# A change to a kernel

A Trainium2 kernel in raw Bass. Each change is traced through the code before it is run; then its result is given, and at the end why.

## The inputs

The reference program's inputs, by name, type and shape:

~~~text
x: float32 [6250, 256]
src: int32 [200000]
dst: int32 [200000]
L0_gnn_W1: float32 [256, 256]
L0_gnn_att_src1: float32 [4, 64]
L0_gnn_att_dst1: float32 [4, 64]
L0_gnn_b1: float32 [256]
L0_gnn_W2: float32 [256, 256]
L0_gnn_att_src2: float32 [1, 256]
L0_gnn_att_dst2: float32 [1, 256]
L0_gnn_b2: float32 [256]
L0_ffn_gate_w: float32 [256, 8]
L0_ffn_gate_b: float32 [8]
L0_ffn_W1: float32 [8, 256, 512]
L0_ffn_b1: float32 [8, 512]
L0_ffn_W2: float32 [8, 512, 256]
L0_ffn_b2: float32 [8, 256]
~~~

## The kernel

This version passes the check below. Parts that the changes do not touch are left out, as marked.

~~~python
import concourse.bass as bass
from concourse import mybir
from contextlib import ExitStack
F32 = mybir.dt.float32
I32 = mybir.dt.int32
BF16 = mybir.dt.bfloat16
U32 = mybir.dt.uint32
ALU = mybir.AluOpType
ACT = mybir.ActivationFunctionType
AX = mybir.AxisListType
RMAX = bass.bass_isa.ReduceOp.max
P = 128
N = 6250
E = 200000
D = 256
HEADS = 4
HID = 512
EXPERTS = 8
NT = -(-N // P)
LAST = N - (NT - 1) * P
W = 128
G = W // P
WINDOWS = -(-E // W)
WROWS = -(-WINDOWS // 16) * 16
ST = 8
SPLIT = 14
STEPS = -(-(WINDOWS + NT - 1) // (2 * ST)) * 2
# ... lines 28 to 37 left out
    def __init__(self, eng, sem, base=0):
        self.eng, self.sem, self.base, self.n = eng, sem, base, 0
    def then_wait(self, instruction, carrier=None, before=0):
        self.n += 1
        instruction.then_inc(self.sem, 1)
        self.eng.wait_ge(self.sem, self.base + self.n)
        if carrier is not None:
            carrier.after_waits(before)
class Carrier:
    def __init__(self, eng, vector_or_gpsimd, cell, sem):
        self.eng, self.ops, self.cell, self.sem = eng, vector_or_gpsimd, cell, sem
    def after_waits(self, before):
        if not number(before) or before > 0:
            self.eng.wait_ge(self.sem, before)
        self.ops.tensor_tensor(self.cell[:, 1:2], self.cell[:, 0:1], self.cell[:, 0:1], ALU.add).then_inc(self.sem, 1)
def steps(eng, count, body, ways=2, peeled=1):
# ... lines 54 to 56 left out
    with eng.Fori(peeled, tail // ways) as turn:
        for way in range(ways):
            body(turn * ways + way, way, turn)
    for step in range(tail, count):
        body(step, step % ways, step // ways)
def number(step):
    return isinstance(step, int)
def early(step):
    return number(step) and step < 2
def build(nc, x, src, dst, w1, a_src1, a_dst1, b1, w2, a_src2, a_dst2, b2,
          gate_w, gate_b, fw1, fb1, fw2, fb2, out):
    with ExitStack() as ctx:
# ... lines 69 to 73 left out
        keep.col = k("col", [P, P], F32)
        keep.minus_node = k("minus_node", [P, 1], F32)
        keep.bank = [ctx.enter_context(nc.psum_tensor(f"bank{n}", [P, 512], F32)) for n in range(8)]
        keep.acc = k("acc", [P, NT + 1, D + HEADS], F32)
# ... lines 78 to 81 left out
        keep.tile_row = dram("tile_row", [BLOCKS, P], I32)
        keep.table = [dram("table1", [NT * P, D + HEADS], F32), dram("table2", [NT * P, D + 1], F32)]
        keep.mid = dram("mid_x", [NT * P, D], F32)
        keep.sent = dram("sent", [SLOTS, D], F32)
        keep.back = dram("back", [SLOTS, D], F32)
        keep.expert_row = dram("expert_row", [1, P], I32)
        with ExitStack() as edge_ctx:
            eb = keep.within(edge_ctx)
            eb.src_idx = eb.sb("src_idx", [P, ITEMS, G], I32)
            eb.dst_loc = eb.sb("dst_loc", [P, ITEMS, G], F32)
# ... lines 92 to 97 stand in the diff
            weights_phase(nc, keep, eb, 1, w1, a_src1, a_dst1, HEADS)
            project_phase(nc, keep, eb, 1, HEADS, x, None)
            shift_phase(nc, keep, eb, 1, HEADS)
            edge_phase(nc, keep, eb, 1, HEADS)
            weights_phase(nc, keep, eb, 2, w2, a_src2, a_dst2, 1)
            project_phase(nc, keep, eb, 2, 1, None, b1)
            shift_phase(nc, keep, eb, 2, 1)
            edge_phase(nc, keep, eb, 2, 1, clear=keep.sent)
        keep.clear_semaphores()
        with ExitStack() as ffn_ctx:
# ... lines 108 to 121 left out
class Buffers:
# ... lines 123 to 127 left out
    def sb(self, name, shape, dt):
        return self.ctx.enter_context(self.nc.sbuf_tensor(name, shape, dt))
    def sem(self, name):
        self.sems.append(self.nc.alloc_semaphore(name=name))
        return self.sems[-1]
# ... lines 133 to 136 left out
def plan_phase(nc, kp, eb, src, dst):
    main = E // W
    rest = E - main * W
    with ExitStack() as ctx:
        b = kp.within(ctx)
        first = b.sb("first", [WROWS // SPLIT, SPLIT * W], I32)
# ... lines 143 to 180 left out
        rows = WROWS // SPLIT
        with nc.Block() as block:
            @block.gpsimd
            def _(pool):
# ... lines 185 to 197 left out
                for blk in range(BLOCKS):
                    if blk >= 2:
                        pool.wait_ge(val_ready, 2 * (blk - 1))
                    for n, table in enumerate((kp.src_win, kp.dst_win)):
                        pool.indirect_dma_start(raw[:, blk % 2, n, :], None, table,
                                                bass.IndirectOffsetOnAxis(win_i[:, blk:blk + 1], 0)).then_inc(
                                                    raw_in[blk % 2], 16)
            @block.sync
            def _(sp):
# ... lines 207 to 220 left out
                sp.dma_start(first[:, :], kp.dst_win.rearrange("(p a) b -> p (a b)", a=SPLIT)).then_inc(first_in, 16)
# ... lines 222 to 230 left out
                    sp.wait_ge(loc_ready, blk + 1)
                    if blk >= 1:
                        sp.wait_ge(loc_written, 16 * blk)
                    sp.dma_start(kp.loc_row[blk * P:(blk + 1) * P, :], loc16[:, blk % 2, :]).then_inc(loc_written, 16)
                sp.wait_ge(loc_written, 16 * BLOCKS)
            @block.vector
            def _(dve):
                done = Done(dve, dve_done)
                nc.vector.memset(pad_src[:, :], 0).then_inc(pads_ready, 1)
# ... lines 240 to 246 stand in the diff
                dve.wait_ge(const_done, 5)
                done.then_wait(nc.vector.tensor_copy(firstf[:, :], first[:, ::W]))
                done.then_wait(nc.vector.tensor_tensor(
                    below[:, :, :], firstf[:, :].unsqueeze(1).to_broadcast([rows, NT + 1, SPLIT]),
                    low[0:rows, :].unsqueeze(2).to_broadcast([rows, NT + 1, SPLIT]), ALU.is_lt))
                nc.vector.tensor_reduce(count[:, :], below[:, :, :], AX.X, ALU.add).then_inc(count_ready, 1)
                dve.wait_ge(c_ready, 1)
                done.then_wait(nc.vector.tensor_copy(c[:, :], kp.bank[0][:, 0:NT + 1]))
                done.then_wait(nc.vector.tensor_scalar(start[:, :], c[:, 0:NT], -1.0, 0.0, ALU.add, ALU.max))
                done.then_wait(nc.vector.tensor_tensor(length[:, :], c[:, 1:NT + 1], start[:, :], ALU.subtract))
                done.then_wait(nc.vector.tensor_tensor_scan(end[:, :], length[:, :], zero[:, :], 0.0, ALU.add, ALU.add))
                done.then_wait(nc.vector.tensor_tensor(off[:, :], c[:, 1:NT + 1], end[:, :], ALU.subtract))
                item_b = item[:, :].unsqueeze(2).to_broadcast([P, BLOCKS, NT])
                done.then_wait(nc.vector.tensor_tensor(
                    cmp[:, :, :], end[:, :].unsqueeze(1).to_broadcast([P, BLOCKS, NT]), item_b, ALU.is_le))
                done.then_wait(nc.vector.tensor_reduce(tile_f[:, :], cmp[:, :, :], AX.X, ALU.add))
                done.then_wait(nc.vector.tensor_copy(tile_i[:, :], tile_f[:, :]))
                done.then_wait(nc.vector.tensor_single_scalar(low_of[:, :], tile_f[:, :], float(P), ALU.mult))
                done.then_wait(nc.vector.tensor_tensor(
                    cmp[:, :, :], low_of[:, :].unsqueeze(2).to_broadcast([P, BLOCKS, NT]),
                    low[:, 0:NT].unsqueeze(1).to_broadcast([P, BLOCKS, NT]), ALU.is_equal))
                done.then_wait(nc.vector.tensor_tensor(
                    cmp[:, :, :], cmp[:, :, :], off[:, :].unsqueeze(1).to_broadcast([P, BLOCKS, NT]), ALU.mult))
                done.then_wait(nc.vector.tensor_reduce(win_f[:, :], cmp[:, :, :], AX.X, ALU.add))
                done.then_wait(nc.vector.tensor_tensor(win_f[:, :], win_f[:, :], item[:, :], ALU.add))
                done.then_wait(nc.vector.tensor_single_scalar(win_f[:, :], win_f[:, :], float(WROWS - 1), ALU.min))
                nc.vector.tensor_copy(win_i[:, :], win_f[:, :]).then_inc(win_ready, 1)
                for blk in range(BLOCKS):
# ... lines 275 to 278 left out
                    nc.vector.tensor_scalar(val[:, blk % 2, 1, :], raw[:, blk % 2, 1, :], low_of[:, blk:blk + 1],
                                            None, ALU.subtract).then_inc(val_ready, 1)
# ... lines 281 to 285 left out
            def _(pe):
# ... lines 287 to 289 left out
                for blk in range(BLOCKS):
# ... lines 291 to 293 left out
                    for n in range(2):
                        for g in range(G):
                            last = nc.tensor.transpose(kp.bank[1 + 2 * (blk % 2) + n][:, g * P:(g + 1) * P],
                                                       val[:, blk % 2, n, g * P:(g + 1) * P], kp.ident[:, :])
                    last.then_inc(turned, 1)
            @block.scalar
            def _(act):
                for blk in range(BLOCKS):
                    act.wait_ge(turned, blk + 1)
                    few = min(P, ITEMS - blk * P)
                    for n, dest in enumerate((eb.src_idx, eb.dst_loc)):
                        for g in range(G):
                            nc.scalar.copy(dest[:, blk * P:blk * P + few, g],
                                           kp.bank[1 + 2 * (blk % 2) + n][:, g * P:g * P + few]).then_inc(stored, 1)
                act.wait_ge(stored, 2 * G * BLOCKS)
def weights_phase(nc, kp, eb, layer, w, a_src, a_dst, heads):
    per = D // heads
    with ExitStack() as ctx:
# ... lines 312 to 321 left out
        with nc.Block() as block:
# ... lines 323 to 336 left out
            def _(dve):
                nc.vector.memset(a[:, :, :], 0.0).then_inc(zeroed, 1)
                dve.wait_ge(turned, 1)
                for c in range(2):
                    last = nc.vector.tensor_copy(wt[:, c, :], kp.bank[c][:, 0:D])
                last.then_inc(wt_ready, 1)
                dve.wait_ge(product, 1)
                for c in range(2):
                    last = nc.vector.tensor_copy(eb.wx[:, c, D:D + 2 * heads], kp.bank[2 + c][:, 0:2 * heads])
                last.then_inc(copied, 1)
                dve.wait_ge(copied, 1)
            @block.tensor
            def _(pe):
                pe.wait_ge(w_in, 32)
                for c in range(2):
                    for o in range(2):
                        last = nc.tensor.transpose(kp.bank[o][:, c * P:(c + 1) * P], eb.wx[:, c, o * P:(o + 1) * P],
                                                   kp.ident[:, :])
                last.then_inc(turned, 1)
                pe.wait_ge(wt_ready, 1)
                pe.wait_ge(a_in, 16 * 2 * heads * max(1, per // P))
                for c in range(2):
                    for o in range(2):
                        last = nc.tensor.matmul(kp.bank[2 + c][:, 0:2 * heads], wt[:, o, c * P:(c + 1) * P],
                                                a[:, o, :], start=(o == 0), stop=(o == 1))
                last.then_inc(product, 1)
def project_phase(nc, kp, eb, layer, heads, x, bias):
    table = kp.table[layer - 1]
    R = D + heads
    C = D + 2 * heads
    SETS = 4
    with ExitStack() as ctx:
# ... lines 369 to 397 left out
        with nc.Block() as block:
            @block.sync
            def _(sp):
                if bias is not None:
                    sp.dma_start(bias_b[:, :], bias.unsqueeze(0).to_broadcast([P, D])).then_inc(bias_in, 16)
                def load(t, way, turn):
# ... lines 404 to 407 left out
                    else:
                        sp.dma_start(xt[:, way, :], x[bass.ds(t * P, P), :]).then_inc(x_in[way], 16)
# ... lines 410 to 413 left out
            def _(pool):
                def store(t, way, turn):
                    pool.wait_ge(kept, t + 1)
                    pool.dma_start(table[bass.ds(t * P, P), :], kp.acc[:, t, 0:R]).then_inc(table_out, 16)
# ... lines 418 to 420 left out
            def _(dve):
                first = Done(dve, begun_dve)
                second = Done(dve, done_dve)
                met = Carrier(dve, nc.vector, kp.cell[:, 0:2], norm_waits_met)
                def begin_norm(t, way, turn):
                    first.base, first.n = t * 2, 0
                    dve.wait_ge(x_in[way], (turn + 1) * 16)
                    first.then_wait(nc.vector.bn_stats(st[:, way, :], xt[:, way, :]), carrier=met, before=t)
                    first.then_wait(nc.vector.bn_aggr(mv[:, way, :], st[:, way, :]))
                    nc.vector.tensor_single_scalar(rs[:, way, 0:1], mv[:, way, 1:2], 1e-5, ALU.add
                                                   ).then_inc(begun, 1)
                def end_norm(t, way):
# ... lines 433 to 437 left out
                    nc.vector.tensor_scalar(y[:, way, :], xt[:, way, :], mv[:, way, 0:1], rs[:, way, 1:2],
                                            ALU.subtract, ALU.mult).then_inc(y_ready, 1)
                def begin_elu(t, way, turn):
                    first.base, first.n = t, 0
                    o = xt[:, way, :]
                    first.then_wait(nc.vector.tensor_tensor(
# ... lines 444 to 446 left out
                    nc.vector.tensor_tensor(o, o, bias_b[:, :], ALU.add).then_inc(begun, 1)
                def end_elu(t, way):
# ... lines 449 to 451 left out
                    nc.vector.scalar_tensor_tensor(y[:, way, :], neg[:, way, :], -1.0, pos[:, way, :], ALU.add,
                                                   ALU.add).then_inc(y_ready, 1)
# ... lines 454 to 484 left out
            def _(pe):
                def turn_tile(t, way):
# ... lines 487 to 489 left out
                    for c in range(2):
                        last = nc.tensor.transpose(turn_bank[way % 2][:, c * P:(c + 1) * P],
                                                   y[:, way, c * P:(c + 1) * P], kp.ident[:, :])
                    last.then_inc(turned, 1)
                def multiply(t, way):
# ... lines 495 to 497 left out
                    for c in range(2):
                        last = nc.tensor.matmul(prod[way % 2][:, 0:C], yt[:, way % 2, c * P:(c + 1) * P],
                                                eb.wx[:, c, 0:C], start=(c == 0), stop=(c == 1))
                    last.then_inc(product, 1)
# ... lines 502 to 534 left out
def shift_phase(nc, kp, eb, layer, heads):
    H = heads
    R = D + H
    with ExitStack() as ctx:
# ... lines 539 to 541 left out
        spread = b.sb(f"spread_{layer}", [P, HEADS], F32)
# ... lines 543 to 561 left out
        arg_ready = b.sem(f"self_arg_ready_{layer}")
# ... lines 563 to 565 left out
        with nc.Block() as block:
            @block.gpsimd
            def _(pool):
# ... lines 569 to 574 left out
                with pool.If(is_wide > 0):
                    met.after_waits(0)
                    with pool.Fori(0, ITEMS) as i:
                        pool.wait_ge(idx_ready, i + 1)
                        met.after_waits(i + 1)
                        for g in range(G):
                            pool.indirect_dma_start(row[:, g, :], None, kp.table[layer - 1],
                                                    bass.IndirectOffsetOnAxis(idx[:, g:g + 1], 0)).then_inc(row_in, 16)
            @block.scalar
            def _(act):
# ... lines 585 to 590 left out
                act.wait_ge(arg_ready, 1)
                nc.scalar.activation(ws[:, :, 0:H], z[:, :, 0:H], ACT.Exp).then_inc(ws_ready, 1)
            @block.tensor
            def _(pe):
                pe.wait_ge(wide_ready, 1)
                is_wide = pe.value_load(wide[0:1, 0:1], min_val=0, max_val=1)
                with pe.If(is_wide > 0):
                    with pe.Fori(0, ITEMS) as i:
                        pe.wait_ge(cand_ready, i + 1)
                        for g in range(G):
                            for h in range(H):
                                last = nc.tensor.transpose(kp.bank[g][:, h * P:(h + 1) * P], cand[:, g, h, :],
                                                           kp.ident[:, :])
                        last.then_inc(turned, 1)
            @block.vector
            def _(dve):
# ... lines 607 to 609 left out
                done.then_wait(nc.vector.tensor_reduce(ends[:, H:2 * H], full, AX.X, ALU.min))
# ... lines 611 to 616 left out
                done.then_wait(nc.vector.tensor_tensor(spread[:, 0:H], all_ends[:, 0:H], all_ends[:, H:2 * H], ALU.add))
                done.then_wait(nc.vector.tensor_reduce(wide_f[:, :], spread[:, 0:H], AX.X, ALU.max))
# ... lines 619 to 624 left out
                with dve.If(is_wide > 0):
# ... lines 626 to 629 left out
                    with dve.Fori(0, ITEMS) as i:
                        slow.base, slow.n = i * (1 + 2 * G), 0
                        t = dve.value_load(eb.tile_of[0:1, bass.ds(i, 1)], min_val=0, max_val=NT)
                        slow.then_wait(nc.vector.tensor_tensor(
                            pen[:, :, :], kp.col[:, :].unsqueeze(1).to_broadcast([P, G, P]),
                            eb.dst_loc[:, i, :].unsqueeze(2).to_broadcast([P, G, P]), ALU.is_equal))
                        slow.then_wait(nc.vector.tensor_scalar(pen[:, :, :], pen[:, :, :], -1.0, BIG,
                                                               ALU.add, ALU.mult))
                        dve.wait_ge(row_in, (i + 1) * (16 * G))
                        for g in range(G):
                            for h in range(H):
                                last = nc.vector.tensor_scalar(cand[:, g, h, :], pen[:, g, :],
                                                               row[:, g, D + h:D + h + 1], None, ALU.add)
                        last.then_inc(cand_ready, 1)
                        dve.wait_ge(turned, i + 1)
                        for g in range(G):
                            last = nc.vector.tensor_reduce(
                                best[:, g * H:(g + 1) * H],
                                kp.bank[g][:, 0:H * P].rearrange("p (h e) -> p h e", h=H), AX.X, ALU.max)
                            slow.then_wait(last)
# ... lines 650 to 653 left out
                                                ).then_inc(taken, 1)
                        dve.wait_ge(taken, i + 2)
                dve.wait_ge(dve_done, done.n)
                done.then_wait(nc.vector.tensor_copy(eb.du[:, 0:NT, 0:H], d_all))
                done.then_wait(nc.vector.tensor_tensor(z[:, :, 0:H], eb.seg[:, 0:NT, 0:H], d_all, ALU.add))
                done.then_wait(nc.vector.scalar_tensor_tensor(eb.du[:, 0:NT, H:2 * H], z[:, :, 0:H], SLOPE,
                                                              z[:, :, 0:H], ALU.mult, ALU.max))
                done.then_wait(nc.vector.tensor_tensor(z[:, :, 0:H], s_all, d_all, ALU.add))
                done.then_wait(nc.vector.scalar_tensor_tensor(z[:, :, 0:H], z[:, :, 0:H], SLOPE, z[:, :, 0:H],
                                                              ALU.mult, ALU.max))
# ... lines 664 to 669 stand in the diff
                done.then_wait(nc.vector.tensor_tensor(
                    own, own, ws[:, :, 0:H].unsqueeze(3).to_broadcast([P, NT, H, D // H]), ALU.mult))
def edge_phase(nc, kp, eb, layer, heads, clear=None):
    H = heads
# ... lines 674 to 687 stand in the diff
        idx_ready = b.sem(f"idx_ready_{layer}")
        rows_in = [b.sem(f"rows_in{j}_{layer}") for j in range(SETS)]
        hit_ready = b.sem(f"hit_ready_{layer}")
        loc_in = [b.sem(f"loc_in{j}_{layer}") for j in range(2)]
        gap_ready = b.sem(f"gap_ready_{layer}")
        hit_t_ready = b.sem(f"hit_t_ready_{layer}")
        spread = b.sem(f"du_spread_{layer}")
        arg_done = b.sem(f"arg_dve_done_{layer}")
        arg_ready = b.sem(f"arg_ready_{layer}")
        bounded = b.sem(f"arg_bounded_{layer}")
        weight_ready = b.sem(f"weight_ready_{layer}")
        scaled = b.sem(f"rows_scaled_{layer}")
# ... lines 700 to 707 stand in the diff
        sent_zeroed = b.sem(f"sent_zeroed_{layer}")
        with nc.Block() as block:
            @block.sync
            def _(sp):
                if clear is not None:
                    sp.wait_ge(zeros_ready, 2)
                    sp.dma_start(clear.rearrange("(n p) d -> p n d", p=P),
                                 zeros[:, :].unsqueeze(1).to_broadcast([P, SLOT_TILES, D])).then_inc(sent_zeroed, 16)
                def load(s, way, turn):
                    if not early(s):
                        sp.wait_ge(gap_ready, s - 1)
                    step_rows = kp.loc_row[bass.ds(s * ST, ST), :]
                    sp.dma_start(loc[:, way, :], step_rows.rearrange("i w -> (i w)").unsqueeze(0).to_broadcast(
                        [P, ST * P])).then_inc(loc_in[way], 16)
                steps(sp, STEPS, load)
# ... lines 723 to 725 left out
            def _(pool):
                freed = pool.alloc_register(f"pool_rows_freed_{layer}")
                pool.reg_mov(freed, ST)
                def gather(s, way, turn):
                    if not number(s):
                        rows_freed = pool.snap(freed, min_val=ST, max_val=ITEMS)
                    pool.wait_ge(idx_ready, s + 1)
                    if not number(s):
                        pool.wait_ge(summed, rows_freed)
                        pool.reg_add(freed, freed, ST)
                    elif s >= SETS:
                        pool.wait_ge(summed, (s - SETS + 1) * ST)
                    for n in range(ST):
                        pool.indirect_dma_start(rows[:, way, n, 0:R], None, table,
                                                bass.IndirectOffsetOnAxis(idx[:, way, n:n + 1], 0)).then_inc(
# ... lines 741 to 743 left out
            def _(act):
                def stage(s, way, turn):
                    if not number(s) or s >= SETS:
                        act.wait_ge(rows_in[way], turn * (16 * ST))
                    nc.scalar.copy(idx[:, way, :], eb.src_idx[:, bass.ds(s * ST, ST), 0]).then_inc(idx_ready, 1)
                def make_hit_t(s, way, pair):
                    act.wait_ge(loc_in[way % 2], (pair + 1) * 16)
# ... lines 751 to 755 left out
                    if not early(s):
                        act.wait_ge(spread, s - 1)
                    nc.scalar.activation(hit_t[:, way % 2, :, :].rearrange("p n e -> p (n e)"), gap[:, :], ACT.Relu,
                                         bias=kp.ones[:, 0:1], scale=-1.0).then_inc(hit_t_ready, 1)
                def weigh(s, way):
                    a = arg[:, way % 2, :, :]
                    act.wait_ge(arg_ready, s + 1)
# ... lines 763 to 765 left out
                    nc.scalar.activation(rows[:, way, :, D:D + H], a, ACT.Exp, scale=-1.0).then_inc(weight_ready, 1)
                def step(s, way, turn):
                    if not number(s) or s + 3 < STEPS:
                        stage(s + 3, (way + 3) % SETS, turn + (way + 3) // SETS)
                    if not number(s) or s + 2 < STEPS:
                        make_hit_t(s + 2, (way + 2) % SETS, turn * 2 + (way + 2) // 2)
                    if not number(s) or s + 1 < STEPS:
                        weigh(s + 1, (way + 1) % SETS)
                for first in range(3):
                    stage(first, first, 0)
                make_hit_t(0, 0, 0)
                make_hit_t(1, 1, 0)
                weigh(0, 0)
                steps(act, STEPS, step, SETS)
            @block.tensor
            def _(pe):
                t_regs = [pe.alloc_register(f"pe_tile{m}_{layer}") for m in range(ST)]
                def spread_du(s, way):
# ... lines 784 to 794 stand in the diff
                        if n % PIECE == 0:
                            pe.wait_ge(scaled, s * PIECES + n // PIECE + 1)
                        if not number(s) or s * ST + n >= 4:
                            pe.wait_ge(added, s * ST + n - 3)
                        nc.tensor.matmul(sum_bank[n % 4][:, 0:R], hit[:, way, n, :], rows[:, way, n, 0:R],
                                         start=True, stop=True).then_inc(summed, 1)
                def step(s, way, turn):
                    sum_rows(s, way, range(0, 4))
                    if not number(s) or s + 2 < STEPS:
                        spread_du(s + 2, (way + 2) % SETS)
                    sum_rows(s, way, range(4, ST))
                spread_du(0, 0)
                spread_du(1, 1)
                steps(pe, STEPS, step, SETS)
# ... lines 809 to 833 stand in the diff
                    some = slice(piece * PIECE, (piece + 1) * PIECE)
                    r = rows[:, way, some, 0:D].rearrange("p n (h f) -> p n h f", h=H)
                    nc.vector.tensor_tensor(
                        r, r, weight[:, some, :].unsqueeze(3).to_broadcast([P, PIECE, H, D // H]), ALU.mult
                    ).then_inc(scaled, 1)
                def add_sum(s, n):
                    t = dve.snap(t_regs[n], min_val=0, max_val=NT)
                    if not number(s) or s * ST + n > 0:
                        dve.wait_ge(added, s * ST + n)
                    dve.wait_ge(summed, s * ST + n + 1)
                    nc.vector.tensor_tensor(kp.acc[:, t, 0:R], kp.acc[:, t, 0:R], sum_bank[n % 4][:, 0:R], ALU.add
                                            ).then_inc(added, 1)
# ... lines 846 to 872 stand in the diff
                    scale_rows(0, 0, piece)
                steps(dve, STEPS, step, SETS)
                dve.load(t_regs, eb.tile_of[0:1, bass.ds((STEPS - 1) * ST, ST)])
                for n in range(ST):
                    add_sum(STEPS - 1, n)
                dve.wait_ge(added, ITEMS)
def route_norm_phase(nc, kp, fb, x, b2, gate_w, fw1, fw2, fb1, fb2):
    SETS = 4
    with ExitStack() as ctx:
        b = kp.within(ctx)
# ... lines 883 to 909 left out
        with nc.Block() as block:
            @block.sync
            def _(sp):
                sp.dma_start(bias_b[:, :], b2.unsqueeze(0).to_broadcast([P, D])).then_inc(small_in, 16)
# ... lines 914 to 916 left out
                def load(t, way, turn):
# ... lines 918 to 921 left out
                    else:
                        sp.dma_start(xt[:, way, :], x[bass.ds(t * P, P), :]).then_inc(x_in[way], 16)
                steps(sp, NT, load, SETS)
            @block.gpsimd
            def _(pool):
                def store(t, way, turn):
                    pool.wait_ge(mid_ready, t + 1)
                    pool.dma_start(kp.mid[bass.ds(t * P, P), :], mid[:, way, :]).then_inc(mid_out[way], 16)
# ... lines 930 to 933 left out
            def _(dve):
                first = Done(dve, begun_dve)
                second = Done(dve, done_dve)
                met = Carrier(dve, nc.vector, kp.cell[:, 0:2], mid_waits_met)
                def begin(t, way, turn):
                    first.base, first.n = t * 3, 0
                    dve.wait_ge(x_in[way], (turn + 1) * 16)
                    if not number(t) or t >= SETS:
                        dve.wait_ge(y_kept, t - SETS + 1)
                        dve.wait_ge(turned, t - SETS + 1)
                        dve.wait_ge(mid_out[way], turn * 16)
                    first.then_wait(nc.vector.scalar_tensor_tensor(y[:, way, :], kp.acc[:, t, 0:D], share[:, t:t + 1]
                                                                   if number(t) else share[:, bass.ds(t, 1)],
                                                                   bias_b[:, :], ALU.mult, ALU.add))
                    nc.vector.tensor_tensor(mid[:, way, :], xt[:, way, :], y[:, way, :], ALU.add).then_inc(mid_ready, 1)
                    dve.wait_ge(mid_ready, t + 1)
                    first.then_wait(nc.vector.bn_stats(st[:, way, :], mid[:, way, :]), carrier=met, before=t)
                    first.then_wait(nc.vector.bn_aggr(mv[:, way, :], st[:, way, :]))
                    nc.vector.tensor_single_scalar(rs[:, way, 0:1], mv[:, way, 1:2], 1e-5, ALU.add
                                                   ).then_inc(var_ready, 1)
                def end(t, way):
# ... lines 955 to 957 left out
                    nc.vector.tensor_scalar(y[:, way, :], mid[:, way, :], mv[:, way, 0:1], rs[:, way, 1:2],
                                            ALU.subtract, ALU.mult).then_inc(y_ready, 1)
# ... lines 960 to 984 left out
            def _(pe):
                def turn_tile(t, way):
# ... lines 987 to 989 left out
                    for c in range(2):
                        last = nc.tensor.transpose(kp.bank[way % 2][:, c * P:(c + 1) * P],
                                                   y[:, way, c * P:(c + 1) * P], kp.ident[:, :])
                    last.then_inc(turned, 1)
                def multiply(t, way):
# ... lines 995 to 997 left out
                    for c in range(2):
                        last = nc.tensor.matmul(kp.bank[2 + way % 2][:, 0:EXPERTS],
                                                yt[:, way % 2, c * P:(c + 1) * P], gate[:, c, :],
                                                start=(c == 0), stop=(c == 1))
                    last.then_inc(product, 1)
# ... lines 1003 to 1010 left out
            def _(act):
# ... lines 1012 to 1014 left out
                act.dma_start(fb.b1[:, :, :], fb1.unsqueeze(0).to_broadcast([P, EXPERTS, HID])).then_inc(fb.loads, 16)
                act.dma_start(fb.b2[:, :, :], fb2.unsqueeze(0).to_broadcast([P, EXPERTS, D])).then_inc(fb.loads, 16)
# ... lines 1017 to 1019 left out
                def copy_turned(t, way):
# ... lines 1021 to 1025 left out
                    nc.scalar.copy(yt[:, way % 2, :], kp.bank[way % 2][:, 0:D]).then_inc(yt_ready, 1)
# ... lines 1027 to 1036 left out
def route_phase(nc, kp, fb, gate_b):
    X = EXPERTS
    with ExitStack() as ctx:
# ... lines 1040 to 1062 left out
        arg_ready = b.sem("gate_arg_ready")
# ... lines 1064 to 1068 left out
        with nc.Block() as block:
            @block.sync
            def _(sp):
                sp.dma_start(gb[:, :], gate_b.unsqueeze(0).to_broadcast([P, X])).then_inc(gb_in, 16)
# ... lines 1073 to 1088 left out
            def _(act):
                act.wait_ge(arg_ready, 1)
# ... lines 1091 to 1100 left out
            def _(dve):
# ... lines 1102 to 1108 left out
                done.then_wait(tt(fb.logits[:, :, :], fb.logits[:, :, :], over_t(gb[:, :]), ALU.add))
                done.then_wait(nc.vector.tensor_reduce(top[:, :], fb.logits[:, :, :], AX.X, ALU.max))
                tt(tmp[:, :, :], fb.logits[:, :, :], over_e(top[:, :]), ALU.subtract).then_inc(arg_ready, 1)
                dve.wait_ge(exp_ready, 1)
                done.then_wait(nc.vector.tensor_reduce(top[:, :], prob[:, :, :], AX.X, ALU.add))
                done.then_wait(nc.vector.reciprocal(top[:, :], top[:, :]))
                done.then_wait(tt(prob[:, :, :], prob[:, :, :], over_e(top[:, :]), ALU.mult))
                for a in range(2):
                    done.then_wait(nc.vector.tensor_reduce(fb.pick[:, :, a], prob[:, :, :], AX.X, ALU.max))
                    done.then_wait(tt(tmp[:, :, :], prob[:, :, :], over_e(fb.pick[:, :, a]), ALU.is_equal))
                    done.then_wait(tt(tmp[:, :, :], tmp[:, :, :], over_t(down[:, :]), ALU.mult))
                    done.then_wait(nc.vector.tensor_reduce(top[:, :], tmp[:, :, :], AX.X, ALU.max))
                    done.then_wait(tt(one[:, a, :, :], over_t(down[:, :]), over_e(top[:, :]), ALU.is_equal))
# ... lines 1122 to 1124 left out
                done.then_wait(tt(tmp[:, :, :], one[:, 0, :, :], one[:, 1, :, :], ALU.add))
# ... lines 1126 to 1133 left out
                done.then_wait(ts(n_f[:, :], cum[:, NT - 1, :], float(P - 1), None, ALU.add))
# ... lines 1135 to 1137 left out
                done.then_wait(nc.vector.tensor_tensor_scan(last_tile[:, :], n_f[:, :], zero[:, 0:X], 0.0,
                                                            ALU.add, ALU.add))
                done.then_wait(tt(base[:, :], last_tile[:, :], n_f[:, :], ALU.subtract))
                done.then_wait(ts(base[:, :], base[:, :], float(P), None, ALU.mult))
                done.then_wait(tt(cum[:, :, :], cum[:, :, :], tot[:, :, :], ALU.subtract))
                done.then_wait(tt(cum[:, :, :], cum[:, :, :], over_t(base[:, :]), ALU.add))
                done.then_wait(tt(cum[:, :, :].rearrange("p t e -> p (t e)"),
                                  cum[:, :, :].rearrange("p t e -> p (t e)"), kp.bank[0][:, 0:NT * X], ALU.add))
                for a in range(2):
                    done.then_wait(tt(tmp[:, :, :], cum[:, :, :], one[:, a, :, :], ALU.mult))
                    done.then_wait(nc.vector.tensor_reduce(slot_f[:, a, :], tmp[:, :, :], AX.X, ALU.add))
                nc.vector.tensor_copy(fb.slot[:, :, :], slot_f[:, :, :]).then_inc(slots_ready, 1)
                done.then_wait(tt(past[:, :, :], last_tile[0:1, :].unsqueeze(1).to_broadcast([1, P, X]),
                                  kp.col[0:1, :].unsqueeze(2).to_broadcast([1, P, X]), ALU.is_le))
                done.then_wait(nc.vector.tensor_reduce(exp_f[:, :], past[:, :, :], AX.X, ALU.add))
                done.then_wait(ts(exp_f[:, :], exp_f[:, :], float(X - 1), None, ALU.min))
                done.then_wait(nc.vector.tensor_copy(fb.expert_of[:, :], exp_f[:, :]))
def expert_phase(nc, kp, fb):
    HC = HID // P
    with ExitStack() as ctx:
# ... lines 1158 to 1175 left out
        with nc.Block() as block:
            @block.sync
            def _(sp):
                def load(k, j, pair):
                    if not early(k):
                        sp.wait_ge(x_turned, k - 1)
                    sp.dma_start(xe[:, j, :], kp.sent[bass.ds(k * P, P), :]).then_inc(x_in[j], 16)
                steps(sp, T, load)
            @block.gpsimd
            def _(pool):
                def store(k, j, pair):
                    pool.wait_ge(y_ready, k + 1)
                    pool.dma_start(kp.back[bass.ds(k * P, P), :], ye[:, j, :]).then_inc(y_out[j], 16)
# ... lines 1189 to 1192 left out
            def _(pe):
                def expert(k):
                    return pe.value_load(fb.expert_of[0:1, bass.ds(k, 1)], min_val=0, max_val=EXPERTS - 1)
                def turn_x(k, j, pair):
# ... lines 1197 to 1199 left out
                    for c in range(2):
                        last = nc.tensor.transpose(kp.bank[j][:, c * P:(c + 1) * P], xe[:, j, c * P:(c + 1) * P],
                                                   kp.ident[:, :])
                    last.then_inc(x_turned, 1)
                def up(k, j, pair):
# ... lines 1205 to 1208 left out
                    for c in range(2):
                        last = nc.tensor.matmul(kp.bank[2 + j][:, :], xet[:, j, c * P:(c + 1) * P], fb.w1[:, e, c, :],
                                                start=(c == 0), stop=(c == 1))
                    last.then_inc(up_done, 1)
                def turn_h(k, j, pair):
# ... lines 1214 to 1216 left out
                    for c in range(HC):
                        last = nc.tensor.transpose(kp.bank[4 + j][:, c * P:(c + 1) * P], hid[:, j, c * P:(c + 1) * P],
                                                   kp.ident[:, :])
                    last.then_inc(h_turned, 1)
                def down(k, j, pair):
# ... lines 1222 to 1225 left out
                    for c in range(HC):
                        last = nc.tensor.matmul(kp.bank[6 + j][:, 0:D], hidt[:, j, c * P:(c + 1) * P],
# ... lines 1228 to 1293 left out
def combine_phase(nc, kp, fb, out):
    with ExitStack() as ctx:
        b = kp.within(ctx)
        SETS = 4
# ... lines 1298 to 1306 left out
        with nc.Block() as block:
# ... lines 1308 to 1333 left out
            def _(dve):
                def add(t, j, turn):
# ... lines 1336 to 1365 left out
~~~

## The check

Each version is built for the chip and then run in the instruction-level simulator with its race detector on. The run must end, and the outputs must be finite and agree with the reference within bounds. A version can fail by a data race, a semaphore race, a deadlock, NaN or inf, wrong values, a read of memory that it has not written, or a refusal by the build. The simulator fills memory that was never written with NaN and refuses most reads of bytes that still belong to an earlier tile.

## Change 1, to the kernel above

~~~diff
--- before.py
+++ after.py
@@ -92,6 +92,7 @@
             eb.tile_of = eb.sb("tile_of", [1, BLOCKS * P], I32)
             eb.sd = eb.sb("sd", [P, NT, 2 * HEADS], F32)
             eb.du = eb.sb("du", [P, NT + 1, 2 * HEADS], F32)
+            eb.du3 = eb.sb("du3", [P, NT + 1, 3, 2 * HEADS], BF16)
             eb.wx = eb.sb("wx", [P, 2, D + 2 * HEADS], F32)
             eb.seg = eb.sb("seg", [P, NT + 1, HEADS], F32)
             plan_phase(nc, keep, eb, src, dst)
@@ -240,7 +241,7 @@
                 nc.vector.memset(pad_dst[:, :], NOWHERE).then_inc(pads_ready, 1)
                 nc.vector.memset(zero[:, :], 0.0)
                 nc.vector.memset(kp.cell[:, :], 0.0)
-                nc.vector.memset(eb.du[:, NT, :], 0.0)
+                nc.vector.memset(eb.du3[:, NT, :, :], 0.0)
                 nc.vector.memset(kp.acc[:, NT, :], 0.0)
                 done.then_wait(nc.vector.memset(kp.ones[:, :], 1.0))
                 dve.wait_ge(first_in, 16)
@@ -664,6 +665,12 @@
                 done.then_wait(nc.vector.tensor_tensor(z[:, :, 0:H], z[:, :, 0:H], eb.du[:, 0:NT, H:2 * H],
                                                        ALU.subtract))
                 nc.vector.tensor_single_scalar(z[:, :, 0:H], z[:, :, 0:H], 0.0, ALU.min).then_inc(arg_ready, 1)
+                left = eb.du[:, 0:NT, 0:2 * H]
+                for piece in range(3):
+                    part = eb.du3[:, 0:NT, piece, 0:2 * H]
+                    done.then_wait(nc.vector.tensor_copy(part, left))
+                    if piece < 2:
+                        done.then_wait(nc.vector.tensor_tensor(left, left, part, ALU.subtract))
                 dve.wait_ge(ws_ready, 1)
                 nc.vector.tensor_copy(kp.acc[:, 0:NT, D:D + H], ws[:, :, 0:H])
                 own = kp.acc[:, 0:NT, 0:D].rearrange("p t (h f) -> p t h f", h=H)
@@ -674,14 +681,15 @@
     R = D + H
     table = kp.table[layer - 1]
     SETS = 4
-    PIECES = 4
+    PIECES = 2
     PIECE = ST // PIECES
+    PAIR = 2
     with ExitStack() as ctx:
         b = kp.within(ctx)
         idx = b.sb(f"idx_{layer}", [P, SETS, ST], I32)
         rows = b.sb(f"rows_{layer}", [P, SETS, ST, D + HEADS], F32)
         hit = b.sb(f"hit_{layer}", [P, SETS, ST, P], F32)
-        hit_t = b.sb(f"hit_t_{layer}", [P, 2, ST, P], F32)
+        hit_t = b.sb(f"hit_t_{layer}", [P, 2, ST, P], BF16)
         loc = b.sb(f"loc_{layer}", [P, 2, ST * P], BF16)
         gap = b.sb(f"gap_{layer}", [P, ST * P], BF16)
         arg = b.sb(f"arg_{layer}", [P, 2, ST, H], F32)
@@ -700,8 +708,10 @@
         summed = b.sem(f"rows_summed_{layer}")
         added = b.sem(f"sums_added_{layer}")
         weight = kp.bank[0][:, 0:ST * H].rearrange("p (n h) -> p n h", n=ST)
-        col = kp.bank[0][:, P:2 * P]
+        col = kp.bank[1][:, 0:P]
+        du_edge = kp.bank[1][:, P:P + ST * 2 * H].rearrange("p (n c) -> p n c", n=ST)
         du_bank = kp.bank[2:4]
+        du_kept = b.sem(f"du_kept_{layer}")
         sum_bank = kp.bank[4:8]
         zeros = b.sb(f"zeros_{layer}", [P, D], F32)
         zeros_ready = b.sem(f"zeros_ready_{layer}")
@@ -784,11 +794,12 @@
                     pe.load(t_regs, eb.tile_of[0:1, bass.ds(s * ST, ST)])
                     pe.wait_ge(hit_t_ready, s + 1)
                     if not early(s):
-                        pe.wait_ge(arg_ready, s - 1)
+                        pe.wait_ge(du_kept, s - 1)
                     for n in range(ST):
                         t = pe.snap(t_regs[n], min_val=0, max_val=NT)
-                        last = nc.tensor.matmul(du_bank[way % 2][:, n * 2 * H:(n + 1) * 2 * H],
-                                                hit_t[:, way % 2, n, :], eb.du[:, t, 0:2 * H], start=True, stop=True)
+                        last = nc.tensor.matmul(du_bank[way % 2][:, n * 6 * H:(n + 1) * 6 * H],
+                                                hit_t[:, way % 2, n, :], eb.du3[:, t, :, 0:2 * H],
+                                                start=True, stop=True)
                     last.then_inc(spread, 1)
                 def sum_rows(s, way, chunks):
                     for n in chunks:
@@ -809,25 +820,31 @@
             @block.vector
             def _(dve):
                 t_regs = [dve.alloc_register(f"dve_tile{m}_{layer}") for m in range(ST)]
-                def make_hit(s, way):
+                def make_hit(s, way, pair):
+                    some = slice(pair * PAIR, (pair + 1) * PAIR)
                     nc.vector.tensor_tensor(
-                        hit[:, way, :, :], col.unsqueeze(1).to_broadcast([P, ST, P]),
-                        eb.dst_loc[:, bass.ds(s * ST, ST), :].to_broadcast([P, ST, P]), ALU.is_equal
-                    ).then_inc(hit_ready, 1)
+                        hit[:, way, some, :], col.unsqueeze(1).to_broadcast([P, PAIR, P]),
+                        eb.dst_loc[:, bass.ds(s * ST + pair * PAIR, PAIR), :].to_broadcast([P, PAIR, P]),
+                        ALU.is_equal).then_inc(hit_ready, 1)
+                def keep_du(s, way):
+                    dve.wait_ge(spread, s + 1)
+                    if not number(s) or s >= 1:
+                        dve.wait_ge(arg_ready, s)
+                    spread_out = du_bank[way % 2][:, 0:ST * 6 * H].rearrange("p (n k c) -> p n c k", n=ST, k=3)
+                    nc.vector.tensor_reduce(du_edge, spread_out, AX.X, ALU.add).then_inc(du_kept, 1)
                 def make_arg(s, way, turn, stage):
                     a = arg[:, way % 2, :, :]
-                    du = du_bank[way % 2][:, 0:ST * 2 * H].rearrange("p (n c) -> p n c", n=ST)
                     if stage == 0:
+                        dve.wait_ge(du_kept, s + 1)
                         dve.wait_ge(rows_in[way], (turn + 1) * (16 * ST))
-                        dve.wait_ge(spread, s + 1)
-                        nc.vector.tensor_tensor(a, rows[:, way, :, D:D + H], du[:, :, 0:H], ALU.add
+                        nc.vector.tensor_tensor(a, rows[:, way, :, D:D + H], du_edge[:, :, 0:H], ALU.add
                                                 ).then_inc(arg_done, 1)
                     if stage == 1:
                         dve.wait_ge(arg_done, s * 2 + 1)
                         nc.vector.scalar_tensor_tensor(a, a, SLOPE, a, ALU.mult, ALU.max).then_inc(arg_done, 1)
                     if stage == 2:
                         dve.wait_ge(arg_done, s * 2 + 2)
-                        nc.vector.tensor_tensor(a, a, du[:, :, H:2 * H], ALU.subtract).then_inc(arg_ready, 1)
+                        nc.vector.tensor_tensor(a, a, du_edge[:, :, H:2 * H], ALU.subtract).then_inc(arg_ready, 1)
                 def scale_rows(s, way, piece):
                     if piece == 0:
                         dve.wait_ge(weight_ready, s * 2 + 2)
@@ -846,27 +863,44 @@
                 def step(s, way, turn):
                     follows = not number(s) or s >= 1
                     ahead = not number(s) or s + 1 < STEPS
+                    far = not number(s) or s + 2 < STEPS
+                    nxt, later = (way + 1) % SETS, (way + 2) % SETS
                     if follows:
                         dve.load(t_regs, eb.tile_of[0:1, bass.ds((s - 1) * ST, ST)])
+                        add_sum(s - 1, 0)
+                    if far:
+                        make_hit(s + 2, later, 0)
+                    if follows:
+                        add_sum(s - 1, 1)
+                    if far:
+                        make_hit(s + 2, later, 1)
+                    if follows:
+                        add_sum(s - 1, 2)
+                    if ahead:
+                        keep_du(s + 1, nxt)
+                    if follows:
+                        add_sum(s - 1, 3)
                     for stage in range(3):
                         if ahead:
-                            make_arg(s + 1, (way + 1) % SETS, turn + (way + 1) // SETS, stage)
+                            make_arg(s + 1, nxt, turn + (way + 1) // SETS, stage)
                         if follows:
-                            add_sum(s - 1, stage)
+                            add_sum(s - 1, 4 + stage)
+                    if far:
+                        make_hit(s + 2, later, 2)
                     if follows:
-                        add_sum(s - 1, 3)
-                    for piece in range(PIECES):
-                        if ahead:
-                            scale_rows(s + 1, (way + 1) % SETS, piece)
-                        if follows:
-                            add_sum(s - 1, 4 + piece)
-                    if not number(s) or s + 3 < STEPS:
-                        make_hit(s + 3, (way + 3) % SETS)
+                        add_sum(s - 1, 7)
+                    if far:
+                        make_hit(s + 2, later, 3)
+                    if ahead:
+                        for piece in range(PIECES):
+                            scale_rows(s + 1, nxt, piece)
                 nc.vector.tensor_copy(col, kp.col[:, :]).then_inc(zeros_ready, 1)
                 nc.vector.memset(zeros[:, :], 0.0).then_inc(zeros_ready, 1)
                 dve.wait_ge(zeros_ready, 2)
-                for first in range(3):
-                    make_hit(first, first)
+                for first in range(2):
+                    for pair in range(ST // PAIR):
+                        make_hit(first, first, pair)
+                keep_du(0, 0)
                 for stage in range(3):
                     make_arg(0, 0, 0, stage)
                 for piece in range(PIECES):
~~~

### Trace

1. Hunks in order.
 - Setup: adds `eb.du3`, [P, 50, 3, 8] BF16 (NT = 49).
 - Plan: the memset of `eb.du[:, NT, :]` becomes one of `eb.du3[:, NT, :, :]`.
 - Shift: five instructions split `eb.du[:, 0:NT, 0:2*H]` into three BF16 parts.
 - Edge setup: `PIECES` 4 to 2, `PAIR = 2`, `hit_t` to BF16.
 - Edge PSUM: `col` moves to bank 1 columns 0..127, `du_edge` takes bank 1 from column 128, and semaphore `du_kept` is added.
 - PE: `spread_du` waits on `du_kept` and writes `6 * H` columns per item.
 - DVE functions: `make_hit` by pairs, new `keep_du`, and `make_arg` reads `du_edge`.
 - DVE step and prologue: new order, with hits two steps ahead instead of three.

2. Space. `du3` takes 50*3*8*2 = 2400 bytes per partition. `hit_t` falls from 2*8*128*4 = 8192 to 4096, so the edge phase shrinks by 1696 bytes. The other phases under `edge_ctx` grow by 2400. Their totals cannot be formed from the printed buffers, and the growth is small.

3. Is row NT of the table still written before PE reads it? `t` lies in 0..NT. The memset fills `du3[:, NT, :, :]` in the plan block, and `done.then_wait` on `kp.ones` follows it on DVE. `shift_phase` fills 0:NT, and its loop covers pieces 0, 1 and 2. In layer 2, H = 1 and columns 0:2 of each piece are rewritten; row NT stays zero. The printed lines of the edge phase no longer read `eb.du`, so the dropped memset leaves no reader of its NT row.

4. Is the split right? `part` takes the rounded `left`, then `left` subtracts it; each is followed by `done.then_wait`, so every same-engine read after write has a semaphore, which the Trainium skill's VectorE page says is needed. Two subtractions and a third rounding keep about 24 bits. The last readers of the original du are the `z` operations above. The last of those, the subtraction of `eb.du[:, 0:NT, H:2 * H]`, is itself inside `done.then_wait`. The ACT Exp reads `z`, not du. The destruction of `left` is therefore late enough.

5. Matmul layout. Stationary `hit_t` and moving `du3` are both BF16; the indicator values 0 and 1 are exact. Output columns `n*6*H .. (n+1)*6*H` end at 192 for H = 4 and 48 for H = 1, within one bank. The moving operand is [P, 3, 2H], so within an item the output order is piece, then column. `keep_du` views it as `"p (n k c) -> p n c k"` with k = 3, hence c = 2H, and reduces over k. That agrees for both layers. The output is declared flat, with 24 or 6 elements, against a 3-D moving operand with the same count; the Trainium skill does not say whether a rank difference matters, and the printed lines show no rule against it.

6. DVE operand rules. The PSUM page says that VectorE may take one tensor input from PSUM. `make_hit` has `col` in PSUM and `dst_loc` in SBUF. `make_arg` stage 0 has `rows` in SBUF and `du_edge` in PSUM; stage 2 has `a` in SBUF and `du_edge`. `keep_du` has one PSUM input and an fp32 PSUM output. All are legal.

7. Bank sharing. In the printed edge lines bank 1 belongs to DVE alone, whereas bank 0 now holds only `weight`. Could PE write the du bank while DVE reduces it? `spread_du(2)` waits `du_kept >= 1`, which is `keep_du(0)`, same bank. For s = 100 the wait is 99, meaning `keep_du(0..98)`; bank 100%2 was last read for step 98. The two banks therefore alternate safely.

8. `du_edge` is single. `keep_du(0)` has no earlier reader. `keep_du(1)` waits `arg_ready >= 1`, after stage 2 of step 0. `keep_du(100)` waits 100, covering stage 2 of step 99. Stage 0 waits `du_kept >= s + 1`. Stage 2 needs no new wait, since stage 0 already met that one.

9. Hit slots. `make_hit(s+2, (way+2)%4)` overwrites what step s-2 used. In step 4, slot 2 held step 2; before it `add_sum(3, 0)` waits `summed >= 25`, which counts all 24 sums of steps 0..2, and the TensorE page says MATMULs complete in program order. In steps 0 and 1, slots 2 and 3 are fresh. The prologue makes steps 0 and 1, step 0 makes 2, and step 199 makes 201, with STEPS = 2*ceil(1611/16) = 202. Four pairs cover items 0..7.

10. Does PE read a hit before it is written? `sum_rows(s)` waits for `scaled`, not `hit_ready`. The hits of step s are issued in DVE step s-2, and `scale_rows(s)` in step s-1. In between, stage 1 and stage 2 of `make_arg(s)` wait for DVE instructions issued after those hits, and `scale_rows` waits for `weight_ready`. The queue is strict FIFO, and a DRAIN separates one instruction's start from the previous pipe emptying, so the hits are long written when `scaled` rises. `hit_ready` now counts four per step; no printed line waits on it. The ACT lines 751 to 755 and 763 to 765 are left out.

11. `scaled` counts. DVE gives 2 per step. PE waits `s*2 + n//4 + 1` at n = 0 and n = 4: for step 0 values 1 and 2, for step 100 values 201 and 202, for step 201 values 403 and 404. Items 0..3 and 4..7 match the two slices. The ACT guard on `weight` reuse is `act.wait_ge(arg_ready, s + 1)` in `weigh`: stage 2 of `make_arg(s)` follows `scale_rows(s - 1)` on DVE.

12. Deadlock around the new `keep_du` in the middle of a step? Step 0: `spread_du(0)` and `(1)` need only `hit_t_ready`, and ACT makes hit_t 0 and 1 before `weigh(0)`. DVE does `keep_du(0)`, args and scales of 0, then `keep_du(1)`. Step 100: `keep_du(101)` needs `spread_du(101)`, which PE issues after `sum_rows(99, 0..3)`. Those need `scaled(99)` and `added` up to 792, the adds of step 98, both from DVE step 99 or earlier. `spread_du(101)` waits `du_kept >= 100`, met by `keep_du(99)` in DVE step 98. `make_hit_t(101)` stands before `weigh(100)` in ACT step 99, and DVE already consumed `weigh(100)`. PE's items 4..7 of step 99 need `added` 793 onward, from `add_sum(99, 0)`, ahead of `keep_du`. No cycle appears.

13. Adds: step order gives n = 0, 1, 2, 3, then 4, 5, 6 with the stages, then 7; each waits `added` equal to its predecessor. `t_regs` is loaded before the first. In step 201 `far` and `ahead` are false, yet all eight adds of step 200 run, and the epilogue adds step 201. Total 1616 = ITEMS.

14. Reuse of `arg` and `rows`: `make_arg(s+1)` overwrites the arg half read by `weigh(s-1)`, whose `weight_ready` was awaited by `scale_rows(s-1)`. Gathers are still gated by `summed`.

15. Weighing. No fault was found. The riskiest new access is the single `du_edge`, closed by `dve.wait_ge(arg_ready, s)` and `dve.wait_ge(du_kept, s + 1)`. What remains open is the flat output against the 3-D moving operand at build, and omitted ACT waits. The forecast is that the version passes.

Verdict before the run: it passes the check (chance of passing: 80 in 100).

### Result

The version passed the check. It also gave the right result on a Trainium2 chip.

## Why change 1 passed

A near version failed with a data race:

~~~text
RaceCondition: Single-core race (core 0)
WRITE(hit_1) without proper synchronization with prior op READ(hit_1) which is PE instruction #249, but this WRITE is only synchronized with PE instructions through #248.
Prior Instruction I-2271 :  PE Matmult out=[dt.float32@bank5_set:[[512, 128], [1, 260]]] in=[dt.float32@rows_1_set+260:[[8320, 128], [1, 260]], dt.float32@hit_1_set+128:[[4096, 128], [1, 128]]] start_tensor_calc=True stop_tensor_calc=True tile_size=(128, 128) tile_position=(0, 0)  update:S[rows_summed_1]++1
[cut]
~~~

From that version to this one:

~~~diff
--- before.py
+++ after.py
@@ -864,15 +864,15 @@
                     follows = not number(s) or s >= 1
                     ahead = not number(s) or s + 1 < STEPS
-                    far = not number(s) or s + 3 < STEPS
-                    nxt, third = (way + 1) % SETS, (way + 3) % SETS
+                    far = not number(s) or s + 2 < STEPS
+                    nxt, later = (way + 1) % SETS, (way + 2) % SETS
                     if follows:
                         dve.load(t_regs, eb.tile_of[0:1, bass.ds((s - 1) * ST, ST)])
                         add_sum(s - 1, 0)
                     if far:
-                        make_hit(s + 3, third, 0)
+                        make_hit(s + 2, later, 0)
                     if follows:
                         add_sum(s - 1, 1)
                     if far:
-                        make_hit(s + 3, third, 1)
+                        make_hit(s + 2, later, 1)
                     if follows:
                         add_sum(s - 1, 2)
@@ -887,9 +887,9 @@
                             add_sum(s - 1, 4 + stage)
                     if far:
-                        make_hit(s + 3, third, 2)
+                        make_hit(s + 2, later, 2)
                     if follows:
                         add_sum(s - 1, 7)
                     if far:
-                        make_hit(s + 3, third, 3)
+                        make_hit(s + 2, later, 3)
                     if ahead:
                         for piece in range(PIECES):
@@ -898,5 +898,5 @@
                 nc.vector.memset(zeros[:, :], 0.0).then_inc(zeros_ready, 1)
                 dve.wait_ge(zeros_ready, 2)
-                for first in range(3):
+                for first in range(2):
                     for pair in range(ST // PAIR):
                         make_hit(first, first, pair)
~~~

The place most easily broken is the reuse of a `hit` slot. `hit` has `SETS = 4` slots, so `make_hit(s + 2, later, 0)` overwrites the slot of step s-2. In the previous DVE step `add_sum(s - 2, 7)` already passed `dve.wait_ge(summed, s * ST + n + 1)`, counting every sum of step s-2; the matmuls complete in program order.

The near version called `make_hit(s + 3, third, 0)` there, and (s+3) % 4 is the slot of step s-1. Only `add_sum(s - 1, 0)` preceded it, yet pair 0 covers items 0 and 1. The message shows this: the prior read is `hit_1_set+128` into `bank5_set`, which is slot 0, item 1, and the write is ordered only through #248, likely item 0's matmul. Likely s = 1: the wait is `summed` >= 1, while item 1's read needs 2. Pair 1, after `add_sum(s - 1, 1)`, has the same gap for items 2 and 3 (not run alone).

The kernel before the change also wrote step s+3, but after all eight `add_sum` calls of step s-1. The rule, from the code and the message: an overwrite of bytes that another engine reads needs a wait that covers every earlier reader of those bytes.

The trace in hindsight. The forecast was right. Step 9 decided it: `summed >= 25` before slot 2 is reused counts all 24 sums of steps 0..2, recounted and correct. Step 15 instead ranks `du_edge` as the riskiest access; its two waits hold, but the near run broke at `hit`.

Step 10 is false in "a DRAIN separates one instruction's start from the previous pipe emptying, so the hits are long written". The VectorE page calls the DRAIN a start-to-start gap, not a data-visibility fence, and says an op not held starts earlier. The `arg_done` waits and the FIFO queue remain as its support.

In step 12, "ahead of `keep_du`" holds only for items 4..6: item 7 needs `added` 796, from `add_sum(99, 3)`, which DVE issues after `keep_du(101)`. No cycle follows, since PE issues `spread_du(101)` before items 4..7. The other numbers recount correctly. Step 10 leaves open whether the left-out ACT lines wait on `hit_ready`. The passing run settles the flat output against the 3-D moving operand at build, and the chip run gave the right result.

To carry over. When a producer's writes into a rotating buffer are split and moved between the consumer's waits, check for each part that the waits before it count every earlier reader of the bytes it overwrites, not just the first item; the slot is the step number modulo the sets.
